# Start expert 0's output tiles before token selection ends, and rebuild the b2 bias as a split float32r matmul interleaved with experts 1 and 2

A Trainium2 kernel in raw Bass, reviewed for correctness before it was run.

## The reference

~~~python
import numpy as np
import jax
import jax.numpy as jnp
def _softmax(x, axis=-1):
    return jax.nn.softmax(x, axis=axis)
def _gelu(x):
    return jax.nn.gelu(x, approximate=True)
def _silu(x):
    return jax.nn.silu(x)
def _sigmoid(x):
    return jax.nn.sigmoid(x)
def _layernorm(x, axis=-1, eps=1e-05):
    m = jnp.mean(x, axis=axis, keepdims=True)
    v = jnp.var(x, axis=axis, keepdims=True)
    return (x - m) / jnp.sqrt(v + eps)
def _scatter_add(tgt, idx, src, axis=0):
    return tgt.at[idx].add(src)
def _segment_sum(src, seg, n):
    return jax.ops.segment_sum(src, seg, n)
kernel_name = 'mk_gnn_ffn_d1_gnn_r8_36d904'
def setup_inputs(seed: int=0):
    np.random.seed(seed)
    _w = jnp.asarray
    def _rec_inputs():
        import jax
        import jax.numpy as jnp
        _gk = jax.random.key(seed)
        x = -0.0002117 + 1 * jax.random.normal(jax.random.fold_in(_gk, 1), (1250, 512), jnp.float32)
        src = jax.random.randint(jax.random.fold_in(_gk, 2), (40000,), 0, 1250, jnp.int32)
        dst = jax.random.randint(jax.random.fold_in(_gk, 3), (40000,), 0, 1250, jnp.int32)
        _o = jnp.argsort(dst, stable=True)
        src = src[_o]
        dst = dst[_o]
        return (x, src, dst)
    x, src, dst = _rec_inputs()
    def _L0_gnn_setup():
        import jax, jax.numpy as jnp
        import numpy as np
        N_NODES = 6250
        N_EDGES = 50000
        IN_DIM = 512
        OUT_DIM = 512
        key = jax.random.key(seed)
        k1, k2, k3, k4 = jax.random.split(key, 4)
        x = jax.random.normal(k1, (N_NODES, IN_DIM), dtype=jnp.float32)
        edge_index = jax.random.randint(k2, (2, N_EDGES), 0, N_NODES, dtype=jnp.int64)
        W = jax.random.normal(k3, (OUT_DIM, IN_DIM), dtype=jnp.float32) / np.sqrt(IN_DIM)
        b = jax.random.normal(k4, (OUT_DIM,), dtype=jnp.float32) * 0.01
        return {'x': x, 'edge_index': edge_index, 'W': W, 'b': b}
    _L0_gnn_all = _L0_gnn_setup()
    _L0_gnn_in = {k: v for k, v in _L0_gnn_all.items() if k in ('W', 'b')}
    del _L0_gnn_all
    def _L0_ffn_setup():
        import jax, jax.numpy as jnp
        import numpy as np
        B, T, D = (4, 1024, 512)
        E, F, CAP = (8, 256, 512)
        key = jax.random.key(seed)
        ks = jax.random.split(key, 6)
        s = 0.02
        return {'x': jax.random.normal(ks[0], (B, T, D), dtype=jnp.float32), 'Wr': jax.random.normal(ks[1], (D, E), dtype=jnp.float32) * s, 'W1': jax.random.normal(ks[2], (E, D, F), dtype=jnp.float32) * s, 'b1': jax.random.normal(ks[3], (E, F), dtype=jnp.float32) * s, 'W2': jax.random.normal(ks[4], (E, F, D), dtype=jnp.float32) * s, 'b2': jax.random.normal(ks[5], (E, D), dtype=jnp.float32) * s}
    _L0_ffn_all = _L0_ffn_setup()
    _L0_ffn_in = {k: v for k, v in _L0_ffn_all.items() if k in ('Wr', 'W1', 'b1', 'W2', 'b2')}
    del _L0_ffn_all
    return {'x': x, 'src': src, 'dst': dst, 'L0_gnn_W': _L0_gnn_in['W'], 'L0_gnn_b': _L0_gnn_in['b'], 'L0_ffn_Wr': _L0_ffn_in['Wr'], 'L0_ffn_W1': _L0_ffn_in['W1'], 'L0_ffn_b1': _L0_ffn_in['b1'], 'L0_ffn_W2': _L0_ffn_in['W2'], 'L0_ffn_b2': _L0_ffn_in['b2']}
def reference(x, src, dst, L0_gnn_W, L0_gnn_b, L0_ffn_Wr, L0_ffn_W1, L0_ffn_b1, L0_ffn_W2, L0_ffn_b2):
    import jax
    import jax.numpy as jnp
    def _L0_gnn_ref(x, edge_index, W, b):
        import jax, jax.numpy as jnp
        import numpy as np
        N_NODES = 6250
        N_EDGES = 50000
        IN_DIM = 512
        OUT_DIM = 512
        n = x.shape[0]
        loops = jnp.arange(n, dtype=edge_index.dtype)
        row = jnp.concatenate([edge_index[0], loops])
        col = jnp.concatenate([edge_index[1], loops])
        deg = jax.ops.segment_sum(jnp.ones(row.shape[0], dtype=x.dtype), row, num_segments=n)
        dis = jax.lax.rsqrt(deg)
        norm = dis[row] * dis[col]
        h = x @ W.T + b
        out = jax.ops.segment_sum(norm[:, None] * h[row], col, num_segments=n)
        return jax.nn.relu(out)
    def _L0_ffn_ref(x, Wr, W1, b1, W2, b2):
        import jax, jax.numpy as jnp
        import numpy as np
        B, T, D = (4, 1024, 512)
        E, F, CAP = (8, 256, 512)
        Bb, Tt, Dd = x.shape
        N = Bb * Tt
        C = min(CAP, N)
        x_flat = x.reshape(N, Dd)
        logits = x_flat @ Wr
        probs = jax.nn.softmax(logits, axis=0)
        vals, idx = jax.lax.top_k(probs.T, C)
        selected = x_flat[idx]
        h = jax.nn.gelu(jnp.einsum('ecd,edf->ecf', selected, W1) + b1[:, None, :], approximate=False)
        out_e = jnp.einsum('ecf,efd->ecd', h, W2) + b2[:, None, :]
        weighted = vals[..., None] * out_e
        output = jnp.zeros_like(x_flat).at[idx.reshape(-1)].add(weighted.reshape(-1, Dd))
        return output.reshape(Bb, Tt, Dd)
    edge_index = jnp.stack([src, dst])
    x = x + _L0_gnn_ref(_layernorm(x, axis=-1), edge_index, L0_gnn_W, L0_gnn_b)
    x = x + _L0_ffn_ref(_layernorm(x, axis=-1)[None], L0_ffn_Wr, L0_ffn_W1, L0_ffn_b1, L0_ffn_W2, L0_ffn_b2)[0]
    return x
_drawn_inputs = setup_inputs
def setup_inputs(seed=0):
    import zlib
    import numpy as np
    out = dict(_drawn_inputs(seed))
    spreads = {}
    factors = {'L0_gnn_b': 8.0,
     'L0_ffn_Wr': 8.0,
     'L0_ffn_W1': 8.0,
     'L0_ffn_b1': 52.506,
     'L0_ffn_W2': 8.0,
     'L0_ffn_b2': 64.0}
    for name, (base, spread) in spreads.items():
        noise = np.random.default_rng([zlib.crc32(name.encode()), seed]).standard_normal(out[name].shape)
        drawn = base * np.exp(spread * noise) if base else spread * noise
        out[name] = jnp.asarray(drawn.astype(out[name].dtype))
    for name, factor in factors.items():
        out[name] = (out[name] * factor).astype(out[name].dtype)
    return out
~~~

## The kernel before

This version passed the check below.

Parts that the change does not touch are left out, as marked.

~~~python
from contextlib import ExitStack
import numpy as np
import concourse.bass as bass
from concourse import mybir
ALU = mybir.AluOpType
ACT = mybir.ActivationFunctionType
AX = mybir.AxisListType
F32 = mybir.dt.float32
F32R = mybir.dt.float32r
F16 = mybir.dt.float16
I32 = mybir.dt.int32
P = 128
EPS = 1e-5
ROUND = 12582912.0
def gnn_ffn(nc, x, src, dst, gnn_W, gnn_b, Wr, W1, b1, W2, b2, out):
    N, D = x.shape
    E = src.shape[0]
    NX, _, F = W1.shape
    KC = D // P
    FC = F // P
    TP = 125
    T = N // TP
    CAP = min(512, N)
    ROW = E // TP
    WIN = 10
    NW = N // WIN
    HC = 3
    SLOT = HC * P
    NCH = NW * HC
    NB = 5
    WB = NW // NB
    CB = WB * HC
    GW = 5
    KEYS = WIN + 2
    NK = T * WIN
    SETS = [(0, 3), (3, 5)]
    NROOM = 272
    NPARTS = [(0, 2 * CB), (2 * CB, NROOM), (NROOM, NCH)]
    HSCALE = 16384.0
    G16 = 16
    ROUNDS = 7
    SPLIT = [(0, 120), (120, TP)]
    TG = [(0, 4), (4, 8), (8, 10)]
    assert T * TP == N and TP * ROW == E and NX * G16 == P and NW <= P and NB * WB == NW
    with ExitStack() as ctx:
        def sb(name, shape, dt):
            return ctx.enter_context(nc.sbuf_tensor(name, shape, dt))
        def sem(name):
            return ctx.enter_context(nc.semaphore(name))
        ident = sb("ident", [P, P], F32)
        ident16 = sb("ident16", [P, P], F16)
        ones = sb("ones", [P, P], F32)
        ones16 = sb("ones16", [P, P], F16)
        blk = sb("blk", [P, P], F32)
        win0 = sb("win0", [P, 1], F32)
        rowid = sb("rowid", [P, 1], F32)
        jcol = sb("jcol", [P, 3], F32)
        dst_e = sb("dst_e", [TP, ROW], I32)
        src_e = sb("src_e", [TP, ROW], I32)
        diag16 = sb("diag16", [TP, TP], F16)
        sm = sb("sm", [P, 16], F32)
        smi = sb("smi", [P, 4], I32)
        junk = sb("junk", [P, 1], F32)
        keyM = sb("keyM", [P, NCH + 1], F16)
        keyN = sb("keyN", [P, NCH + 1], F16)
        bn = sb("bn", [TP, T, 6], F32)
        mv = sb("mv", [TP, T, 2], F32)
        rstd = sb("rstd", [TP, 3, T], F32)
        nmr = sb("nmr", [TP, T], F32)
        wsc = sb("wsc", [P, 8, KC], F32)
        gb4 = sb("gb4", [KC, P], F32)
        degp = sb("degp", [TP, T, NB * 2], F32)
# ... lines 73 to 77 left out
        rs2 = sb("rs2", [TP, 4, T], F32)
        b1row = sb("b1row", [NX * FC, P], F32)
        b1col = sb("b1col", [P, NX * FC], F32)
        mx = sb("mx", [P, 8], F32)
        sel = sb("sel", [P, 16], F32)
# ... lines 83 to 96 left out
        AT = at("AT", [P, T, N + 6], F16, 0)
# ... lines 98 to 102 left out
        HB = at("HB", [TP, T, D], F32, end("AT"))
        OHM = at("OHM", [P, P, NCH], F16, end("HB"))
        OHN = at("OHN", [P, NK, NROOM], F16, end("OHM"))
# ... lines 106 to 124 left out
        ohs = at("ohs", [TP, 2, P], F16, end("iota_n"))
        ohd = at("ohd", [TP, 2, N // 5], F16, end("ohs"))
        atp = at("atp", [TP, N // 5], F32, end("ohd"))
        assert end("AT2") <= room
        X1 = at("X1", [TP, T, D], F32, plan["OHM"][0])
        XTh = at("XTh", [P, KC, N], F32R, end("X1"))
        XTl = at("XTl", [P, KC, N], F32R, end("XTh"))
        xn2 = at("xn2", [TP, 2, D], F32, end("XTl"))
        WrN = at("WrN", [P, KC, NX], F32, end("xn2"))
        Wrh = at("Wrh", [P, KC, NX, G16], F32R, end("WrN"))
        Wrl = at("Wrl", [P, KC, NX, G16], F32R, end("Wrh"))
        LG = at("LG", [P, N], F32, end("Wrl"))
        b2z = at("b2z", [P, D], F32, end("LG"))
        W1n = at("W1n", [P, 2, KC, F], F32, end("b2z"))
        W2n = at("W2n", [P, 2, FC, D], F32, end("W1n"))
        assert end("W2n") <= plan["OHN"][0], (end("W2n"), plan["OHN"][0])
        W1h, W1l, W2h, W2l = [], [], [], []
        for n, off in enumerate((plan["HB"][0], plan["OHN"][0])):
            W1h.append(at(f"W1h{n}", [P, KC, F], F32R, off))
            W1l.append(at(f"W1l{n}", [P, KC, F], F32R, end(f"W1h{n}")))
            W2h.append(at(f"W2h{n}", [P, FC, D], F32R, end(f"W1l{n}")))
            W2l.append(at(f"W2l{n}", [P, FC, D], F32R, end(f"W2h{n}")))
        Hh = at("Hh", [P, 2, FC, N], F32R, 0)
        HG = at("HG", [P, 2, 512], F32, end("W2l0"))
        assert end("Hh") <= plan["HB"][0] and end("HG") <= plan["OHM"][0]
        Hl = at("Hl", [P, 2, FC, N], F32R, end("W2l1"))
        EX = at("EX", [P, N], F32, end("Hl"))
        GE = at("GE", [P, N], F32, end("EX"))
        assert end("GE") <= room
        CL = at("CL", [P, N], F32, end("Hh"))
        assert end("CL") <= plan["HB"][0]
        banks = [ctx.enter_context(nc.psum_tensor(f"bank{i}", [P, 512], F32)) for i in range(3)]
        TR = banks[0:2]
        psX = ctx.enter_context(nc.psum_tensor("psX", [P, 3, 512], F32))
        psY = ctx.enter_context(nc.psum_tensor("psY", [P, 2, 512], F32))
        H = [banks[2], psY[:, 0, :]]
        O4 = [banks[0], banks[1], banks[2], psY[:, 0, :]]
        psS = psY[:, 1, :]
        LP = [psX[:, 2, :], psY[:, 0, :], banks[2]]
        psS16 = psS.bitcast(F16)
        AB = [psX, psY]
        s_dst = sem("s_dst")
        s_x = [sem(f"s_x{i}") for i in range(5)]
        s_W = sem("s_W")
        s_gb = sem("s_gb")
        s_ident = sem("s_ident")
        s_const = sem("s_const")
        s_link = sem("s_link")
        s_diag = sem("s_diag")
        s_rowps = sem("s_rowps")
        s_rr = sem("s_rr")
        s_grow = sem("s_grow")
        s_start = sem("s_start")
# ... lines 178 to 227 left out
        s_xn2 = sem("s_xn2")
        s_tr2 = sem("s_tr2")
        s_hi2 = sem("s_hi2")
        s_lo2 = sem("s_lo2")
        s_Wr = sem("s_Wr")
        s_b1 = sem("s_b1")
        s_b2 = sem("s_b2")
        s_b2z = sem("s_b2z")
        s_b1T = sem("s_b1T")
        s_b1c = sem("s_b1c")
        s_wrs = sem("s_wrs")
        s_lgp = sem("s_lgp")
        s_lg = sem("s_lg")
        s_max = sem("s_max")
        s_exp = sem("s_exp")
        s_ind = sem("s_ind")
        s_m16 = sem("s_m16")
        s_w = sem("s_w")
        s_wT = sem("s_wT")
        s_wtok = sem("s_wtok")
        s_b2p = sem("s_b2p")
        s_b2a = sem("s_b2a")
        s_w1n = [sem("s_w1n0"), sem("s_w1n1")]
        s_w2n = [sem("s_w2n0"), sem("s_w2n1")]
        s_w1h = sem("s_w1h")
        s_w2h = sem("s_w2h")
        s_w1l = sem("s_w1l")
        s_w2l = sem("s_w2l")
        s_mm1 = sem("s_mm1")
        s_gelu = sem("s_gelu")
        s_hh = sem("s_hh")
        s_hl = sem("s_hl")
        s_mm2 = sem("s_mm2")
        s_acc = sem("s_acc")
        s_out = sem("s_out")
        sets = len(SETS)
        PIECES = [(f, a, b) for a, b in ((0, 500), (500, 1000), (1000, N)) for f in range(FC)]
        TURNS = {2: {7: 0}, 3: {9: 1}, 4: {}, 5: {4: 2}, 6: {7: 3}, 7: {9: 4}, 8: {11: 5}, 10: {6: 6}}
        NP = len(PIECES)
# ... lines 267 to 272 left out
        def _(sp):
            for a, b in SPLIT:
                sp.dma_start(dst_e[a:b, :], dst_v[a:b, :]).then_inc(s_dst, 16)
            for i in range(5):
                if i == 1:
                    sp.wait_ge(s_grow, 16)
                for a, b in SPLIT:
                    sp.dma_start(HB[a:b, 2 * i:2 * i + 2, :], x_v[a:b, 2 * i:2 * i + 2, :]).then_inc(s_x[i], 16)
            for a, b in SPLIT:
                sp.dma_start(src_e[a:b, :], src_v[a:b, :]).then_inc(s_src, 16)
            sp.dma_start(b1row[:], b1.rearrange("e (f p) -> (e f) p", p=P)).then_inc(s_b1, 16)
            sp.wait_ge(s_counts, 1)
            for i in range(5):
                for a, b in SPLIT:
                    sp.dma_start(X1[a:b, 2 * i:2 * i + 2, :], x_v[a:b, 2 * i:2 * i + 2, :]).then_inc(s_x1[i], 16)
                if i == 0:
                    sp.dma_start(WrN[:], Wr.rearrange("(c p) e -> p c e", p=P)).then_inc(s_Wr, 16)
            for e in range(NX):
                if e >= 2:
                    sp.wait_ge(s_w1l, e - 1)
                    sp.wait_ge(s_w1h, e - 1)
                sp.dma_start(W1n[:, e % 2, :, :], W1[e].rearrange("(c p) f -> p c f", p=P)).then_inc(s_w1n[e % 2], 16)
                if e >= 2:
                    sp.wait_ge(s_w2l, e - 1)
                    sp.wait_ge(s_w2h, e - 1)
                sp.dma_start(W2n[:, e % 2, :, :], W2[e].rearrange("(c p) d -> p c d", p=P)).then_inc(s_w2n[e % 2], 16)
                if e == 0:
                    sp.wait_ge(s_b2z, 1)
                    sp.dma_start(b2z[0:P:G16, :], b2).then_inc(s_b2, 16)
            for i in range(5):
                sp.wait_ge(s_acc, (NX - 1) * T + 2 * i + 2)
                for a, b in SPLIT:
                    sp.dma_start(out_v[a:b, 2 * i:2 * i + 2, :], X1[a:b, 2 * i:2 * i + 2, :]).then_inc(s_out, 16)
            sp.wait_ge(s_out, 16 * 10)
            sp.wait_ge(s_src, 32)
        @block.gpsimd
        def _(pool):
            pool.memset(ident[:], 0.0).then_inc(s_ident, 1)
            pool.memset(ones16[:], 1.0).then_inc(s_const, 1)
            pool.wait_ge(s_ident, 1)
            pool.affine_select(out=ident[:], in_=ident[:], compare_op=ALU.not_equal, fill=1.0, base=0,
                               pattern=[[-1, P]], channel_multiplier=1).then_inc(s_ident, 1)
            pool.iota(win0[:], pattern=[[0, 1]], base=0, channel_multiplier=WIN,
                      allow_small_or_imprecise_dtypes=True).then_inc(s_const, 1)
            pool.memset(ones[:], 1.0).then_inc(s_const, 1)
            pool.memset(OHM[:, TP:P, :].rearrange("p a c -> p (a c)"), 0.0).then_inc(s_pad, 1)
            pool.wait_ge(s_rr, 1)
            pool.indirect_dma_start(out=grow[:], out_offset=None, in_=dst_v,
                                    in_offset=bass.IndirectOffsetOnAxis(ap=smi[0:TP, 0:1], axis=0)
                                    ).then_inc(s_grow, 16)
            pool.wait_ge(s_start, 1)
            for lst, to in ((dst, gd), (src, gs)):
                pool.indirect_dma_start(out=to[:], out_offset=None, in_=lst.rearrange("(a n) -> a n", a=1),
                                        in_offset=bass.IndirectOffsetOnAxis(ap=smi[0:NW, 1:2], axis=1)
                                        ).then_inc(s_gath, 16)
            pool.memset(blk[:], 1.0).then_inc(s_blk, 1)
            pool.iota(rowid[:], pattern=[[0, 1]], base=0, channel_multiplier=1,
                      allow_small_or_imprecise_dtypes=True).then_inc(s_blk, 1)
            blk_v = blk[:].rearrange("p (g j) -> p g j", j=G16)
            pool.wait_ge(s_blk, 2)
            pool.affine_select(out=blk_v, in_=blk_v, compare_op=ALU.is_ge, fill=0.0, base=0,
                               pattern=[[-G16, NX], [0, G16]], channel_multiplier=1).then_inc(s_blk, 1)
            pool.wait_ge(s_blk, 3)
            pool.affine_select(out=blk_v, in_=blk_v, compare_op=ALU.is_ge, fill=0.0, base=G16 - 1,
                               pattern=[[G16, NX], [0, G16]], channel_multiplier=-1).then_inc(s_blk, 1)
            for b in range(NB):
                pool.wait_ge(s_at, min(2 * b + 2, 2 * NB - 1))
                if b == NB - 1:
                    pool.wait_ge(s_at2, 1)
# ... lines 342 to 346 left out
            with pool.If(general):
                pool.iota(iota_n[:], pattern=[[1, N]], base=0, channel_multiplier=0,
                          allow_small_or_imprecise_dtypes=True).then_inc(s_giota, 1)
            pool.wait_ge(s_counts, 1)
            pool.memset(b2z[:], 0.0).then_inc(s_b2z, 1)
            def low(to, full, high, done):
                pool.tensor_tensor(to, full, high.bitcast(F32), ALU.subtract).then_inc(done, 1)
# ... lines 354 to 359 left out
            def low_w2(e):
                if e >= 2:
                    pool.wait_ge(s_mm2, T * (e - 1))
                pool.wait_ge(s_w2h, e + 1)
                pool.wait_ge(s_w2n[e % 2], 16 * (e // 2 + 1))
# ... lines 365 to 368 left out
            for e in range(NX):
                for i, (f, a, b) in enumerate(PIECES):
                    pool.wait_ge(s_hh, e * NP + i + 1)
                    if e >= 2:
                        pool.wait_ge(s_mm2, T * (e - 1))
                    low(Hl[:, e % 2, f, a:b], HG[:, i % 2, 0:b - a], Hh[:, e % 2, f, a:b], s_hl)
                if e + 1 < NX:
# ... lines 376 to 379 left out
        def _(act):
# ... lines 381 to 387 left out
            act.wait_ge(s_ssq, KC)
            act.activation(wsc[:, 1, :], wsc[:, 0, :], ACT.Sqrt, scale=float(D)).then_inc(s_wroot, 1)
            def root(g):
                act.wait_ge(s_var, g + 1)
                act.activation(rstd[:, 1, 2 * g:2 * g + 2], rstd[:, 0, 2 * g:2 * g + 2], ACT.Sqrt).then_inc(s_std, 1)
            def norm(t):
                act.wait_ge(s_nmr, t // 2 + 1)
                act.activation(HB[:, t, :], HB[:, t, :], ACT.Identity, bias=nmr[:, t:t + 1],
                               scale=rstd[:, 2, t:t + 1]).then_inc(s_xn, 1)
            def high_w(c):
                act.wait_ge(s_tr, c + 1)
                act.activation(WTh[:, c, :], TR[c % 2][:], ACT.Copy).then_inc(s_hi, 1)
            def high_x(t):
                act.wait_ge(s_tr, KC + t + 1)
                if t >= 2:
                    act.wait_ge(s_h, t - 1)
                act.activation(XNh[:, t % 2, :, :].rearrange("p a c -> p (a c)"), TR[t % 2][:, 0:KC * TP],
                               ACT.Copy).then_inc(s_hi, 1)
            def hidden(t):
                act.wait_ge(s_h, t + 1)
                act.activation(HB[:, t, :], H[t % 2][0:TP, :], ACT.Copy).then_inc(s_hb, 1)
            for g in range(3):
                root(g)
# ... lines 411 to 437 left out
            for t in range(T):
                act.activation(HDh[:, t, :], HB[:, t, :], ACT.Copy, scale=dis[:, 3, t:t + 1]).then_inc(s_hdh, 1)
            def high_w1(e):
                if e >= 2:
# ... lines 442 to 446 left out
                act.wait_ge(s_w1n[e % 2], 16 * (e // 2 + 1))
                act.activation(W1h[e % 2][:], W1n[:, e % 2, :, :], ACT.Copy).then_inc(s_w1h, 1)
            def high_w2(e):
                if e >= 2:
                    act.wait_ge(s_mm2, T * (e - 1))
                act.wait_ge(s_w2n[e % 2], 16 * (e // 2 + 1))
                act.activation(W2h[e % 2][:], W2n[:, e % 2, :, :], ACT.Copy).then_inc(s_w2h, 1)
            def root2(t):
                act.wait_ge(s_var2, t + 1)
                act.activation(rs2[:, 1, t:t + 1], rs2[:, 0, t:t + 1], ACT.Sqrt).then_inc(s_std2, 1)
            def norm2(t):
                act.wait_ge(s_nmr2, t + 1)
                if t >= 2:
                    act.wait_ge(s_tr2, t - 1)
                act.activation(xn2[:, t % 2, :], X1[:, t, :], ACT.Identity, bias=rs2[:, 3, t:t + 1],
                               scale=rs2[:, 2, t:t + 1]).then_inc(s_xn2, 1)
            def high_x2(t):
                act.wait_ge(s_tr2, t + 1)
                act.activation(XTh[:, :, t * TP:(t + 1) * TP],
                               TR[t % 2][:, 0:KC * TP].rearrange("p (c n) -> p c n", c=KC), ACT.Copy).then_inc(s_hi2, 1)
            for t in range(T):
                if t >= 2:
                    high_x2(t - 2)
                root2(t)
                norm2(t)
                if t == 4:
                    high_w1(0)
                if t == 5:
                    high_w2(0)
            high_x2(T - 2)
            high_x2(T - 1)
            for g, (t0, t1) in enumerate(TG):
                act.wait_ge(s_lgp, g + 1)
                act.activation(LG[:, t0 * TP:t1 * TP], LP[g][:, 0:(t1 - t0) * TP], ACT.Copy).then_inc(s_lg, 1)
            act.wait_ge(s_max, 1)
            act.activation(EX[:], LG[:], ACT.Exp, bias=sel[:, 1:2], accum_out=sel[:, 2:3]).then_inc(s_exp, 1)
            high_w1(1)
            act.wait_ge(s_b1c, 1)
            for e in range(NX):
                for i, (f, a, b) in enumerate(PIECES):
                    n = e * NP + i
                    act.wait_ge(s_mm1, n + 1)
                    if n >= 2:
                        act.wait_ge(s_hl, n - 1)
                    if e >= 2:
                        act.wait_ge(s_mm2, T * (e - 1))
                    act.activation(HG[:, i % 2, 0:b - a], psX[:, i % 3, 0:b - a], ACT.Gelu,
                                   bias=b1col[:, e * FC + f:e * FC + f + 1]).then_inc(s_gelu, 1)
                    act.wait_ge(s_gelu, n + 1)
                    act.activation(Hh[:, e % 2, f, a:b], HG[:, i % 2, 0:b - a], ACT.Copy).then_inc(s_hh, 1)
                if e + 1 < NX:
                    high_w2(e + 1)
                if e + 2 < NX:
                    high_w1(e + 2)
        @block.vector
        def _(dve):
            chain = [0]
            def link(ins):
                chain[0] += 1
                ins.then_inc(s_link, 1)
                dve.wait_ge(s_link, chain[0])
            dve.wait_ge(s_ident, 2)
            link(dve.tensor_copy(ident16[:], ident[:]))
            dve.wait_ge(s_dst, 32)
            dve.tensor_scalar(diag16[:], ident16[0:TP, 0:TP], dst_e[:, 0:1], None, ALU.mult).then_inc(s_diag, 1)
            def stats(t):
                dve.wait_ge(s_x[t // 2], 32)
                link(dve.bn_stats(bn[:, t, :], HB[:, t, :]))
                link(dve.bn_aggr(mv[:, t, :], bn[:, t, :]))
            def variances(g):
                a, b = 2 * g, 2 * g + 2
                dve.tensor_scalar(rstd[:, 0, a:b], mv[:, a:b, 1], EPS, None, ALU.add).then_inc(s_var, 1)
            def scales(g):
                a, b = 2 * g, 2 * g + 2
# ... lines 521 to 548 left out
            for c in range(KC):
                dve.tensor_scalar(Wn[:, c, :], Wn[:, c, :], wsc[:, 6, c:c + 1], None, ALU.mult).then_inc(s_wscale, 1)
            for c in range(KC):
                dve.tensor_scalar(dscale[:, 0, c, :], ident[:], wsc[:, 7, c:c + 1], None, ALU.mult)
# ... lines 553 to 565 left out
            link(dve.tensor_scalar(ek[:, 2, :], ek[:, 1, :], ROUND, -ROUND, ALU.add, ALU.add))
            dve.scalar_tensor_tensor(ek16[:, 0, :], ek[:, 2, :], -float(TP), gs[:], ALU.mult, ALU.add).then_inc(s_ek, 1)
            dve.scalar_tensor_tensor(ek16[:, 1, :], ek[:, 2, :], float(KEYS), ek[:, 0, :], ALU.mult,
                                     ALU.add).then_inc(s_ek, 1)
# ... lines 570 to 600 left out
            for j in range(TP):
                dve.tensor_scalar(OHM[:, j, :], keyM[:, 0:NCH], float(j), None, ALU.is_equal).then_inc(s_m, 1)
                aside(j)
            for n0, n1 in NPARTS:
# ... lines 605 to 627 left out
            dve.wait_ge(s_totps, 1)
            dve.tensor_scalar(flag[:, 0:1], psS[0:1, 0:1], float(E), None, ALU.not_equal).then_inc(s_flag, 1)
            dve.wait_ge(s_flag, 1)
            general = dve.value_load(flag[0:1, 0:1], min_val=0, max_val=1)
            with dve.If(general):
# ... lines 633 to 637 left out
                DC = N // 5
# ... lines 639 to 676 left out
            dve.wait_ge(s_droot, 1)
            dve.reciprocal(dis[:, 3, :], dis[:, 2, :]).then_inc(s_dis, 1)
            dve.wait_ge(s_dis, 1)
            for t in range(T):
                dve.wait_ge(s_hdh, t + 1)
                dve.scalar_tensor_tensor(HDl[:, t, :], HB[:, t, :], dis[:, 3, t:t + 1], HDh[:, t, :], ALU.mult,
                                         ALU.subtract).then_inc(s_hdl, 1)
            dve.wait_ge(s_Wr, 16)
            wide = WrN[:].unsqueeze(3).to_broadcast([P, KC, NX, G16])
            link(dve.tensor_copy(Wrh[:], wide))
            dve.tensor_tensor(Wrl[:], wide, Wrh[:].bitcast(F32), ALU.subtract).then_inc(s_wrs, 1)
            dve.wait_ge(s_blk, 2)
            link(dve.tensor_scalar(jcol[:, 1:2], rowid[:], 1.0 / G16, 0.5 / G16 - 0.5, ALU.mult, ALU.add))
            link(dve.tensor_scalar(jcol[:, 2:3], jcol[:, 1:2], ROUND, -ROUND, ALU.add, ALU.add))
            link(dve.scalar_tensor_tensor(jcol[:, 0:1], jcol[:, 2:3], -float(G16), rowid[:], ALU.mult, ALU.add))
            def low_x2(t):
                dve.wait_ge(s_hi2, t + 1)
                to = XTl[:, :, t * TP:(t + 1) * TP]
                dve.tensor_tensor(to, TR[t % 2][:, 0:KC * TP].rearrange("p (c n) -> p c n", c=KC),
                                  XTh[:, :, t * TP:(t + 1) * TP].bitcast(F32), ALU.subtract).then_inc(s_lo2, 1)
            for t in range(T):
                dve.wait_ge(s_agg, t + 1)
                dve.wait_ge(s_x1[t // 2], 32)
                if t >= 2:
                    dve.wait_ge(s_tr2, t - 1)
                tmp = xn2[:, t % 2, :]
                dve.scalar_tensor_tensor(tmp, H[t % 2][0:TP, :], 0.0, inv_bc[:], ALU.max, ALU.mult).then_inc(s_res, 1)
                dve.wait_ge(s_res, t + 1)
                link(dve.scalar_tensor_tensor(X1[:, t, :], tmp, dis[:, 3, t:t + 1], X1[:, t, :], ALU.mult, ALU.add))
                link(dve.bn_stats(bn2[:, t % 2, :], X1[:, t, :]))
                link(dve.bn_aggr(mv2[:, t, :], bn2[:, t % 2, :]))
                dve.tensor_scalar(rs2[:, 0, t:t + 1], mv2[:, t, 1:2], EPS, None, ALU.add).then_inc(s_var2, 1)
                if t >= 2:
                    low_x2(t - 2)
# ... lines 711 to 716 left out
            dve.wait_ge(s_b1T, 1)
            dve.tensor_copy(b1col[:], psS[:, 256:256 + NX * FC]).then_inc(s_b1c, 1)
            for g, (t0, t1) in enumerate(TG):
                dve.wait_ge(s_lg, g + 1)
# ... lines 721 to 725 left out
            link(dve.tensor_reduce(lows[:, 0, 0:1], mx[:, 4:4 + len(TG)], AX.X, ALU.min))
            dve.tensor_scalar(sel[:, 1:2], sel[:, 0:1], -1.0, None, ALU.mult).then_inc(s_max, 1)
            dve.tensor_tensor(sel[:, 3:4], sel[:, 0:1], lows[:, 0, 0:1], ALU.subtract)
            link(dve.scalar_tensor_tensor(sel[:, 4:5], lows[:, 0, 0:1], -1.0, sel[:, 0:1], ALU.mult, ALU.max))
# ... lines 730 to 732 left out
            for r in range(ROUNDS):
                link(dve.scalar_tensor_tensor(cnt[:, r, 0:1], jcol[:, 0:1], lows[:, r, 1:2], lows[:, r, 0:1], ALU.mult,
                                              ALU.add))
                link(dve.tensor_scalar(GE[:], LG[:], cnt[:, r, 0:1], None, ALU.is_ge, ALU.add, accum_out=cnt[:, r, 1:2]))
                dve.tensor_scalar(cnt[:, r, 2:3], cnt[:, r, 1:2], float(CAP), -1.0 / G16, ALU.is_ge,
                                  ALU.add).then_inc(s_ind, 1)
                link(dve.tensor_scalar(lows[:, r + 1, 1:2], lows[:, r, 1:2], 1.0 / G16, None, ALU.mult))
                dve.wait_ge(s_m16, r + 1)
                link(dve.scalar_tensor_tensor(lows[:, r + 1, 0:1], psS[:, 300 + r:301 + r], lows[:, r, 1:2],
                                              lows[:, r, 0:1], ALU.mult, ALU.add))
            low_t, step = lows[:, ROUNDS, 0:1], lows[:, ROUNDS - 1, 1:2]
            link(dve.scalar_tensor_tensor(sel[:, 10:11], low_t, -1.0, low_t, ALU.mult, ALU.max))
            link(dve.scalar_tensor_tensor(sel[:, 11:12], sel[:, 10:11], 1.2e-7, low_t, ALU.mult, ALU.add))
            link(dve.scalar_tensor_tensor(sel[:, 6:7], step, 2.0, sel[:, 11:12], ALU.mult, ALU.add))
            link(dve.tensor_scalar(GE[:], LG[:], sel[:, 6:7], None, ALU.is_ge, ALU.add, accum_out=sel[:, 7:8]))
            link(dve.scalar_tensor_tensor(CL[:], LG[:], low_t, GE[:], ALU.is_ge, ALU.subtract))
            link(dve.tensor_scalar(sel[:, 8:9], sel[:, 7:8], -1.0, float(CAP), ALU.mult, ALU.add))
            dve.wait_ge(s_exp, 1)
            link(dve.tensor_tensor_scan(LG[:], CL[:], CL[:], 0.0, ALU.add, ALU.bypass))
            link(dve.scalar_tensor_tensor(LG[:], LG[:], sel[:, 8:9], CL[:], ALU.is_le, ALU.mult))
            link(dve.tensor_tensor(LG[:], LG[:], GE[:], ALU.add))
            link(dve.reciprocal(sel[:, 9:10], sel[:, 2:3]))
            dve.scalar_tensor_tensor(EX[:], EX[:], sel[:, 9:10], LG[:], ALU.mult, ALU.mult).then_inc(s_w, 1)
            for g, (t0, t1) in enumerate(TG):
                dve.wait_ge(s_wT, g + 1)
                dve.tensor_copy(wtok[:, t0:t1, :],
                                O4[g][0:TP, 0:(t1 - t0) * P].rearrange("p (t e j) -> p t e j", e=NX, j=G16)[:, :, :, 0]
                                ).then_inc(s_wtok, 1)
            for t in range(T):
                dve.wait_ge(s_b2p, t + 1)
                dve.tensor_tensor(X1[:, t, :], X1[:, t, :], O4[t % 4][0:TP, :], ALU.add).then_inc(s_b2a, 1)
            dve.wait_ge(s_wtok, 3)
            dve.wait_ge(s_b2a, T)
            for e in range(NX):
                for t in range(T):
                    n = e * T + t
                    dve.wait_ge(s_mm2, n + 1)
                    if e >= 1:
                        dve.wait_ge(s_acc, n - T + 1)
                    dve.scalar_tensor_tensor(X1[:, t, :], O4[n % 4][0:TP, :], wtok[:, t, e:e + 1], X1[:, t, :],
                                             ALU.mult, ALU.add).then_inc(s_acc, 1)
        @block.tensor
        def _(pe):
            pe.wait_ge(s_diag, 1)
            pe.wait_ge(s_const, 1)
            pe.matmul(psS[0:TP, 0:TP], ones16[0:TP, 0:TP], diag16[:], start=True, stop=True).then_inc(s_rowps, 1)
            pe.wait_ge(s_gb, 16)
            pe.wait_ge(s_ident, 2)
            pe.wait_ge(s_rr, 1)
            pe.transpose(psS[:, 256:256 + KC], gb4[:], ident[0:KC, 0:KC]).then_inc(s_gbT, 1)
            for c in range(KC):
                if c == 2:
                    pe.wait_ge(s_ek, 2)
                    for k in range(2):
                        for h in range(HC):
                            to = (k * HC + h) * (NW + 1)
                            last = pe.transpose(psS16[:, to:to + NW], ek16[:, k, h * P:(h + 1) * P],
# ... lines 790 to 793 left out
                for o in range(KC):
                    pe.wait_ge(s_wscale, o + 1)
                    last = pe.transpose(TR[c % 2][:, o * P:(o + 1) * P], Wn[:, o, c * P:(c + 1) * P], ident[:])
                last.then_inc(s_tr, 1)
            pe.wait_ge(s_wscale, KC + 1)
# ... lines 799 to 846 left out
            pe.wait_ge(s_tot, 1)
            pe.matmul(psS[0:1, 0:1], tot[:, 0:1], ones[0:TP, 0:1], start=True, stop=True).then_inc(s_totps, 1)
            pe.wait_ge(s_flag, 1)
            general = pe.value_load(flag[0:1, 0:1], min_val=0, max_val=1)
            with pe.If(general):
                DC = N // 5
                pe.matmul(psS[0:1, 0:1], tot[:, 0:1], ones[0:TP, 0:1], start=True, stop=True).then_inc(s_gmm, 1)
                with pe.Fori(0, T) as q:
                    with pe.Fori(0, 5) as d:
# ... lines 856 to 860 left out
                        pe.matmul(psS[0:TP, 0:DC], ohs[:, 1, 0:TP], ohd[:, 1, :], start=False, stop=False,
                                  skip_group_check=True).then_inc(s_gmm, 1)
                        with pe.Fori(1, ROW // 2) as c:
                            pe.wait_ge(s_goh, group * (ROW // 2) + c + 1)
                            pe.matmul(psS[0:TP, 0:DC], ohs[:, 0, 0:TP], ohd[:, 0, :], start=False, stop=False,
                                      skip_group_check=True)
                            pe.matmul(psS[0:TP, 0:DC], ohs[:, 1, 0:TP], ohd[:, 1, :], start=False, stop=False,
                                      skip_group_check=True).then_inc(s_gmm, 1)
            pe.wait_ge(s_counts, 1)
            pe.wait_ge(s_own, T)
            pe.wait_ge(s_b1, 16)
            pe.transpose(psS[:, 256:256 + NX * FC], b1row[:], ident[0:NX * FC, 0:NX * FC]).then_inc(s_b1T, 1)
            def aggregate(t):
                if t >= 2:
# ... lines 875 to 889 left out
            def turn2(t):
# ... lines 891 to 893 left out
                for c in range(KC):
                    last = pe.transpose(TR[t % 2][:, c * TP:(c + 1) * TP], xn2[:, t % 2, c * P:(c + 1) * P],
                                        ident[0:TP, 0:TP])
                last.then_inc(s_tr2, 1)
            def logits(g):
                t0, t1 = TG[g]
                pe.wait_ge(s_lo2, t1)
                pe.wait_ge(s_wrs, 1)
                if g:
# ... lines 903 to 909 left out
            def hidden_piece(e, i, rounds=()):
# ... lines 911 to 918 left out
                for k, (w, z) in enumerate(((W1h, XTh), (W1l, XTh), (W1h, XTl))):
                    for c in range(KC):
                        last = pe.matmul(psX[:, i % 3, 0:b - a], w[e % 2][:, c, f * P:(f + 1) * P],
                                         z[:, c, a:b], start=(k == 0 and c == 0), stop=(k == 2 and c == KC - 1))
                        if (k * KC + c) in rounds:
                            r = rounds[k * KC + c]
                            pe.wait_ge(s_ind, r + 1)
                            pe.matmul(psS[:, 300 + r:301 + r], blk[:], cnt[:, r, 2:3], start=True, stop=True
                                      ).then_inc(s_m16, 1)
                last.then_inc(s_mm1, 1)
            def hidden_layer(e):
                pe.wait_ge(s_w1l, e + 1)
                for i in range(NP):
                    hidden_piece(e, i)
            for t in range(T):
                aggregate(t)
                if t >= 2:
                    turn2(t - 2)
            logits(0)
            turn2(T - 2)
            hidden_piece(0, 0)
            turn2(T - 1)
            logits(1)
            logits(2)
            def output_layer(e):
                pe.wait_ge(s_w2l, e + 1)
                pe.wait_ge(s_hl, NP * (e + 1))
                for t in range(T):
                    n = e * T + t
                    if n >= 4:
                        pe.wait_ge(s_acc, n - 3)
                    for k, (z, w) in enumerate(((Hh, W2h), (Hl, W2h), (Hh, W2l))):
                        for f in range(FC):
                            last = pe.matmul(O4[n % 4][0:TP, :], z[:, e % 2, f, t * TP:(t + 1) * TP],
                                             w[e % 2][:, f, :], start=(k == 0 and f == 0), stop=(k == 2 and f == FC - 1))
                    last.then_inc(s_mm2, 1)
            pe.wait_ge(s_blk, 4)
            for n in range(1, 2 * NP):
                if n == NP:
                    pe.wait_ge(s_w1l, 2)
                hidden_piece(n // NP, n % NP, TURNS.get(n, {}))
            pe.wait_ge(s_w, 1)
            for g, (t0, t1) in enumerate(TG):
                for t in range(t0, t1):
                    last = pe.transpose(O4[g][0:TP, (t - t0) * P:(t - t0 + 1) * P], EX[:, t * TP:(t + 1) * TP], ident[:])
                last.then_inc(s_wT, 1)
            pe.wait_ge(s_b2, 16)
            pe.wait_ge(s_wtok, 3)
            for t in range(T):
                if t >= 4:
                    pe.wait_ge(s_b2a, t - 3)
                pe.matmul(O4[t % 4][0:TP, :], EX[:, t * TP:(t + 1) * TP], b2z[:], start=True, stop=True).then_inc(s_b2p, 1)
            pe.wait_ge(s_b2a, T)
            for e in range(NX):
                output_layer(e)
                if e + 2 < NX:
                    hidden_layer(e + 2)
_INS = ['x', 'src', 'dst', 'L0_gnn_W', 'L0_gnn_b', 'L0_ffn_Wr', 'L0_ffn_W1', 'L0_ffn_b1', 'L0_ffn_W2', 'L0_ffn_b2']
def kernel(**inputs):
    import concourse.bacc as _bacc
    from concourse.bass_utils import run_bass_kernel_spmd as _run
    nc = _bacc.Bacc("TRN2", target_bir_lowering=False, num_devices=1)
    arrays, args = {}, []
    for name in _INS:
        a = np.ascontiguousarray(inputs[name])
        arrays[f"in_{name}"] = a
        args.append(nc.dram_tensor(f"in_{name}", a.shape, mybir.dt.from_np(a.dtype), kind="ExternalInput").ap())
    args.append(nc.dram_tensor("out", inputs["x"].shape, F32, kind="ExternalOutput").ap())
    gnn_ffn(nc, *args)
    return _run(nc, [arrays], core_ids=[0]).results[0]["out"]
~~~

## The change

The first `NU = 5` output tiles of expert 0 do not depend on the routing weights, so PE computes them while VectorE still finishes the top-k selection. ScalarE parks them in the SBUF tile `U`, and VectorE scales them later. The full-fp32 bias matmul is replaced by one float32r matmul per token tile: rows j = 0, 1, 2 of each expert's 16-row group carry high×high, low×high and high×low, selected by the masks in `jm`. The ten bias matmuls and adds are spread over the odd tiles of experts 1 and 2 through the `psB` bank. `GE` and `CL` shrink to fp16, `GE` to make room for `U`.

~~~diff
--- before.py
+++ after.py
@@ -39,8 +39,9 @@
     HSCALE = 16384.0
     G16 = 16
     ROUNDS = 7
     SPLIT = [(0, 120), (120, TP)]
+    NU = 5
     TG = [(0, 4), (4, 8), (8, 10)]
     assert T * TP == N and TP * ROW == E and NX * G16 == P and NW <= P and NB * WB == NW
     with ExitStack() as ctx:
         def sb(name, shape, dt):
@@ -53,8 +54,9 @@
         ones16 = sb("ones16", [P, P], F16)
         blk = sb("blk", [P, P], F32)
         win0 = sb("win0", [P, 1], F32)
         rowid = sb("rowid", [P, 1], F32)
+        jm = sb("jm", [P, 4], F32)
         jcol = sb("jcol", [P, 3], F32)
         dst_e = sb("dst_e", [TP, ROW], I32)
         src_e = sb("src_e", [TP, ROW], I32)
         diag16 = sb("diag16", [TP, TP], F16)
@@ -148,18 +150,25 @@
         HG = at("HG", [P, 2, 512], F32, end("W2l0"))
         assert end("Hh") <= plan["HB"][0] and end("HG") <= plan["OHM"][0]
         Hl = at("Hl", [P, 2, FC, N], F32R, end("W2l1"))
         EX = at("EX", [P, N], F32, end("Hl"))
-        GE = at("GE", [P, N], F32, end("EX"))
-        assert end("GE") <= room
-        CL = at("CL", [P, N], F32, end("Hh"))
-        assert end("CL") <= plan["HB"][0]
+        GE = at("GE", [P, N], F16, end("EX"))
+        U = at("U", [TP, NU, D], F32, end("GE"))
+        assert end("U") <= room, (end("U"), room)
+        CL = at("CL", [P, N], F16, end("Hh"))
+        EXh = at("EXh", [P, N], F32R, end("Hh"))
+        assert end("EXh") <= plan["HB"][0]
+        EXm = at("EXm", [P, N], F32R, plan["LG"][0])
+        b2h = at("b2h", [P, D], F32R, plan["xn2"][0])
+        b2m = at("b2m", [P, D], F32R, end("b2h"))
+        assert end("b2m") <= end("xn2")
         banks = [ctx.enter_context(nc.psum_tensor(f"bank{i}", [P, 512], F32)) for i in range(3)]
         TR = banks[0:2]
         psX = ctx.enter_context(nc.psum_tensor("psX", [P, 3, 512], F32))
         psY = ctx.enter_context(nc.psum_tensor("psY", [P, 2, 512], F32))
         H = [banks[2], psY[:, 0, :]]
         O4 = [banks[0], banks[1], banks[2], psY[:, 0, :]]
+        psB = psY[0:TP, 1, :]
         psS = psY[:, 1, :]
         LP = [psX[:, 2, :], psY[:, 0, :], banks[2]]
         psS16 = psS.bitcast(F16)
         AB = [psX, psY]
@@ -246,8 +255,15 @@
         s_wT = sem("s_wT")
         s_wtok = sem("s_wtok")
         s_b2p = sem("s_b2p")
         s_b2a = sem("s_b2a")
+        s_b2h = sem("s_b2h")
+        s_b2m = sem("s_b2m")
+        s_exm = sem("s_exm")
+        s_exh = sem("s_exh")
+        s_wx = sem("s_wx")
+        s_u = sem("s_u")
+        s_jm = sem("s_jm")
         s_w1n = [sem("s_w1n0"), sem("s_w1n1")]
         s_w2n = [sem("s_w2n0"), sem("s_w2n1")]
         s_w1h = sem("s_w1h")
         s_w2h = sem("s_w2h")
@@ -297,9 +313,10 @@
                     sp.wait_ge(s_w2h, e - 1)
                 sp.dma_start(W2n[:, e % 2, :, :], W2[e].rearrange("(c p) d -> p c d", p=P)).then_inc(s_w2n[e % 2], 16)
                 if e == 0:
                     sp.wait_ge(s_b2z, 1)
-                    sp.dma_start(b2z[0:P:G16, :], b2).then_inc(s_b2, 16)
+                    for j in range(3):
+                        sp.dma_start(b2z[j:P:G16, :], b2).then_inc(s_b2, 16)
             for i in range(5):
                 sp.wait_ge(s_acc, (NX - 1) * T + 2 * i + 2)
                 for a, b in SPLIT:
                     sp.dma_start(out_v[a:b, 2 * i:2 * i + 2, :], X1[a:b, 2 * i:2 * i + 2, :]).then_inc(s_out, 16)
@@ -480,8 +497,14 @@
                 act.activation(LG[:, t0 * TP:t1 * TP], LP[g][:, 0:(t1 - t0) * TP], ACT.Copy).then_inc(s_lg, 1)
             act.wait_ge(s_max, 1)
             act.activation(EX[:], LG[:], ACT.Exp, bias=sel[:, 1:2], accum_out=sel[:, 2:3]).then_inc(s_exp, 1)
             high_w1(1)
+            act.wait_ge(s_b2, 48)
+            act.wait_ge(s_tr2, T)
+            act.wait_ge(s_jm, 1)
+            act.activation(b2h[:], b2z[:], ACT.Copy).then_inc(s_b2h, 1)
+            act.wait_ge(s_b2h, 1)
+            act.activation(b2z[:], b2z[:], ACT.Copy, scale=jm[:, 2:3]).then_inc(s_b2h, 1)
             act.wait_ge(s_b1c, 1)
             for e in range(NX):
                 for i, (f, a, b) in enumerate(PIECES):
                     n = e * NP + i
@@ -493,8 +516,15 @@
                     act.activation(HG[:, i % 2, 0:b - a], psX[:, i % 3, 0:b - a], ACT.Gelu,
                                    bias=b1col[:, e * FC + f:e * FC + f + 1]).then_inc(s_gelu, 1)
                     act.wait_ge(s_gelu, n + 1)
                     act.activation(Hh[:, e % 2, f, a:b], HG[:, i % 2, 0:b - a], ACT.Copy).then_inc(s_hh, 1)
+                if e == 1:
+                    for t in range(NU):
+                        act.wait_ge(s_mm2, t + 1)
+                        act.activation(U[:, t, :], O4[t % 4][0:TP, :], ACT.Copy).then_inc(s_u, 1)
+                    act.wait_ge(s_w, 1)
+                    act.activation(EXh[:], EX[:], ACT.Copy).then_inc(s_exh, 1)
+                    act.activation(LG[:], EX[:], ACT.Copy, scale=jm[:, 0:1]).then_inc(s_exh, 1)
                 if e + 1 < NX:
                     high_w2(e + 1)
                 if e + 2 < NX:
                     high_w1(e + 2)
@@ -688,8 +718,12 @@
             dve.wait_ge(s_blk, 2)
             link(dve.tensor_scalar(jcol[:, 1:2], rowid[:], 1.0 / G16, 0.5 / G16 - 0.5, ALU.mult, ALU.add))
             link(dve.tensor_scalar(jcol[:, 2:3], jcol[:, 1:2], ROUND, -ROUND, ALU.add, ALU.add))
             link(dve.scalar_tensor_tensor(jcol[:, 0:1], jcol[:, 2:3], -float(G16), rowid[:], ALU.mult, ALU.add))
+            for j in range(2):
+                link(dve.tensor_scalar(jm[:, 2 * j:2 * j + 1], jcol[:, 0:1], float(j + 1), None, ALU.is_equal))
+                last = dve.tensor_scalar(jm[:, 2 * j + 1:2 * j + 2], jm[:, 2 * j:2 * j + 1], -2.0, 1.0, ALU.mult, ALU.add)
+            last.then_inc(s_jm, 1)
             def low_x2(t):
                 dve.wait_ge(s_hi2, t + 1)
                 to = XTl[:, :, t * TP:(t + 1) * TP]
                 dve.tensor_tensor(to, TR[t % 2][:, 0:KC * TP].rearrange("p (c n) -> p c n", c=KC),
@@ -755,23 +789,39 @@
             dve.scalar_tensor_tensor(EX[:], EX[:], sel[:, 9:10], LG[:], ALU.mult, ALU.mult).then_inc(s_w, 1)
             for g, (t0, t1) in enumerate(TG):
                 dve.wait_ge(s_wT, g + 1)
                 dve.tensor_copy(wtok[:, t0:t1, :],
-                                O4[g][0:TP, 0:(t1 - t0) * P].rearrange("p (t e j) -> p t e j", e=NX, j=G16)[:, :, :, 0]
-                                ).then_inc(s_wtok, 1)
-            for t in range(T):
-                dve.wait_ge(s_b2p, t + 1)
-                dve.tensor_tensor(X1[:, t, :], X1[:, t, :], O4[t % 4][0:TP, :], ALU.add).then_inc(s_b2a, 1)
+                                O4[g + 1][0:TP, 0:(t1 - t0) * P].rearrange("p (t e j) -> p t e j", e=NX,
+                                                                           j=G16)[:, :, :, 0]).then_inc(s_wtok, 1)
+            dve.wait_ge(s_b2h, 2)
+            dve.scalar_tensor_tensor(b2m[:], b2h[:].bitcast(F32), jm[:, 3:4], b2z[:], ALU.mult, ALU.add
+                                     ).then_inc(s_b2m, 1)
             dve.wait_ge(s_wtok, 3)
-            dve.wait_ge(s_b2a, T)
             for e in range(NX):
                 for t in range(T):
                     n = e * T + t
-                    dve.wait_ge(s_mm2, n + 1)
+                    if n < NU:
+                        dve.wait_ge(s_u, n + 1)
+                    else:
+                        dve.wait_ge(s_mm2, n + 1)
                     if e >= 1:
                         dve.wait_ge(s_acc, n - T + 1)
-                    dve.scalar_tensor_tensor(X1[:, t, :], O4[n % 4][0:TP, :], wtok[:, t, e:e + 1], X1[:, t, :],
+                    if e == 2:
+                        dve.wait_ge(s_b2a, t // 2 + 1)
+                    elif e == 3:
+                        dve.wait_ge(s_b2a, T)
+                    res = U[:, t, :] if n < NU else O4[n % 4][0:TP, :]
+                    dve.scalar_tensor_tensor(X1[:, t, :], res, wtok[:, t, e:e + 1], X1[:, t, :],
                                              ALU.mult, ALU.add).then_inc(s_acc, 1)
+                    if n == NU - 1:
+                        dve.wait_ge(s_exh, 2)
+                        dve.scalar_tensor_tensor(EXm[:], EXh[:].bitcast(F32), jm[:, 1:2], LG[:], ALU.mult, ALU.add
+                                                 ).then_inc(s_exm, 1)
+                    if e in (1, 2) and t % 2 == 1:
+                        k = (e - 1) * T // 2 + t // 2
+                        dve.wait_ge(s_b2p, k + 1)
+                        dve.wait_ge(s_acc, e * T + min(k, t) + 1 if k <= t else (e - 1) * T + k + 1)
+                        dve.tensor_tensor(X1[:, k, :], X1[:, k, :], psB, ALU.add).then_inc(s_b2a, 1)
         @block.tensor
         def _(pe):
             pe.wait_ge(s_diag, 1)
             pe.wait_ge(s_const, 1)
@@ -939,39 +989,48 @@
             hidden_piece(0, 0)
             turn2(T - 1)
             logits(1)
             logits(2)
-            def output_layer(e):
+            def output_layer(e, t0=0, t1=T):
                 pe.wait_ge(s_w2l, e + 1)
                 pe.wait_ge(s_hl, NP * (e + 1))
-                for t in range(T):
+                for t in range(t0, t1):
                     n = e * T + t
-                    if n >= 4:
+                    if 4 <= n < NU:
+                        pe.wait_ge(s_u, n - 3)
+                    elif n == NU:
+                        pe.wait_ge(s_u, NU)
+                        pe.wait_ge(s_wtok, 3)
+                    elif n >= NU + 4:
                         pe.wait_ge(s_acc, n - 3)
                     for k, (z, w) in enumerate(((Hh, W2h), (Hl, W2h), (Hh, W2l))):
                         for f in range(FC):
                             last = pe.matmul(O4[n % 4][0:TP, :], z[:, e % 2, f, t * TP:(t + 1) * TP],
                                              w[e % 2][:, f, :], start=(k == 0 and f == 0), stop=(k == 2 and f == FC - 1))
                     last.then_inc(s_mm2, 1)
+                    if e in (1, 2) and t % 2 == 1:
+                        k = (e - 1) * T // 2 + t // 2
+                        if k == 0:
+                            pe.wait_ge(s_exm, 1)
+                            pe.wait_ge(s_b2m, 1)
+                        else:
+                            pe.wait_ge(s_b2a, k)
+                        pe.matmul(psB, EXm[:, k * TP:(k + 1) * TP], b2m[:], start=True, stop=True).then_inc(s_b2p, 1)
             pe.wait_ge(s_blk, 4)
             for n in range(1, 2 * NP):
                 if n == NP:
                     pe.wait_ge(s_w1l, 2)
                 hidden_piece(n // NP, n % NP, TURNS.get(n, {}))
+            output_layer(0, 0, NU)
             pe.wait_ge(s_w, 1)
             for g, (t0, t1) in enumerate(TG):
+                pe.wait_ge(s_u, g + 2)
                 for t in range(t0, t1):
-                    last = pe.transpose(O4[g][0:TP, (t - t0) * P:(t - t0 + 1) * P], EX[:, t * TP:(t + 1) * TP], ident[:])
+                    last = pe.transpose(O4[g + 1][0:TP, (t - t0) * P:(t - t0 + 1) * P], EX[:, t * TP:(t + 1) * TP],
+                                        ident[:])
                 last.then_inc(s_wT, 1)
-            pe.wait_ge(s_b2, 16)
-            pe.wait_ge(s_wtok, 3)
-            for t in range(T):
-                if t >= 4:
-                    pe.wait_ge(s_b2a, t - 3)
-                pe.matmul(O4[t % 4][0:TP, :], EX[:, t * TP:(t + 1) * TP], b2z[:], start=True, stop=True).then_inc(s_b2p, 1)
-            pe.wait_ge(s_b2a, T)
             for e in range(NX):
-                output_layer(e)
+                output_layer(e, 0 if e else NU)
                 if e + 2 < NX:
                     hidden_layer(e + 2)
 _INS = ['x', 'src', 'dst', 'L0_gnn_W', 'L0_gnn_b', 'L0_ffn_Wr', 'L0_ffn_W1', 'L0_ffn_b1', 'L0_ffn_W2', 'L0_ffn_b2']
 def kernel(**inputs):
~~~

## The check

The check is the build for the chip, then a run in the instruction-level simulator with its race detector on. The run must end, and the outputs must be finite and agree with the reference within bounds. The ways it can end:

A. it passes
B. a data race: two accesses to the same memory (SBUF, PSUM or DRAM) that nothing orders, a PSUM bank conflict among them
C. a semaphore race: a wait that different increments can meet, or an increment or clear that is not ordered with a wait and can change what the wait sees
D. deadlock or hang: instructions wait on each other for ever, whether the build finds the cycle, the simulator stops, or the run times out
E. NaN or inf turns up in an output or on the way
F. wrong values: finite, but they differ from the reference by more than the check allows
G. a read of memory that was never written or still holds another tile's data, or an access out of bounds
H. the build refuses the kernel: no space, an operand or instruction that the hardware rules do not allow, or a check of the builder such as low-precision accumulation
I. the chip stops the program with an error

## The review, before the run

**Space.** With the visible sizes, AT ends at 25120, HB at 45632, OHM at 141632 and OHN at 196032. Hl ends at 178016, EX at 183048, the fp16 `GE` at 185604 and `U` at 195904, below OHN's end. `EXh` ends at 25032, below HB. `b2h` and `b2m` fill `xn2` exactly. `jm` adds 16 bytes; `room` itself is not shown.

**Early output tiles.** `output_layer(0, 0, NU)` no longer waits on `s_w`. The old readers of its banks are still covered. TR is covered by `s_lo2` in `logits`. LP[1] and LP[2] are covered because PE waits `s_ind` up to 7, and VectorE raises it only after `s_lg` reaches 3. Tile 4 reuses O4[0] after `s_u` ≥ 1. The transposes into O4[g+1] wait `s_u` ≥ g+2. Tile 5 waits `s_u` ≥ 5 and `s_wtok` ≥ 3, tile 8 needs only `s_u` ≥ 5, and tile 9 waits `s_acc` ≥ 6. Safe.

**Deadlock.** ScalarE copies `U` after expert 1's pieces. PE has issued all 12 pieces before it needs `s_u`. VectorE's `s_exh` wait at n = 4 depends only on `s_w` and the `U` copies. No cycle.

**Bias operands.** `s_b2` reaches 48 from three DMAs. `b2h` overwrites `xn2` after `s_tr2` ≥ T. `EXh` over `CL`, and the new `LG`, follow `s_w`. `EXm` over `LG` follows `s_exh` ≥ 2. For j = 0, 1, 2 the products are hi·hi, lo·hi and hi·lo; rows with j ≥ 3 of `b2m` are zero. Numerics are sound. 0/1 values are exact in fp16, and the counts go to fp32 outputs.

**psB.** It shares `psS`, whose last reads precede `s_w`. Matmul k waits `s_b2a` ≥ k, and the add waits `s_b2p` ≥ k+1. Safe.

**X1, the least trusted place.** Bias k and expert accumulations both read and write `X1[:, k, :]` on VectorE. The kernel orders such pairs by semaphore everywhere, even ten instructions apart: `dve.wait_ge(s_acc, n - T + 1)`. The Trainium skill's page "VectorE: DVE Perf Modes" says that program order on this engine does not make a read after write safe.

The accumulate-then-bias direction is right. For e = 1 the wait is T+k+1. For e = 2 it is T+k+1, and 30 at k = 9.

The bias-then-accumulate direction for expert 2 is `dve.wait_ge(s_b2a, t // 2 + 1)`. Tile t needs bias t finished, so for t ≤ 8 the count must be t+1. The code waits for 1, 1, 2, 2, 3, 3, 4, 4, 5. Some gaps close indirectly, because PE waits `s_b2a` ≥ k before bias matmul k and VectorE then waits `s_b2p` ≥ k+1:

- Tiles 0 to 3: `s_b2p` ≥ 5 at (1,9) implies biases 0–3.
- Tile 4: `s_b2p` ≥ 6 at (2,1) implies bias 4.
- Tiles 5 and 6: the waits at (2,3) and (2,5) imply biases 5 and 6.
- Tile 7: bias 7 is issued at (2,5). PE waits `s_b2a` ≥ 8 only after matmul (2,7), so `s_mm2` ≥ 28 does not carry it, and the explicit wait is 4. Unordered.
- Tile 8: bias 8 is issued at (2,7), directly before accumulation (2,8). `s_mm2` ≥ 29 implies only biases 0–7, and the explicit wait is 5 where 9 is needed. Unordered.

Accumulations (2,7) and (2,8) therefore read and rewrite `X1[:, 7, :]` and `X1[:, 8, :]` with nothing ordering them after the bias write. A count of `T // 2 + t // 2` would match the biases already issued. Expert 3's `s_b2a` ≥ T comes too late. Values in an in-order simulation would likely still be right, so the race detector is what should object.

A 0.14, B 0.75, C 0.02, D 0.02, E 0.01, F 0.02, G 0.01, H 0.03, I 0.00

Forecast: B.

## The result

The version failed with a data race.

~~~text
RaceCondition: Single-core race (core 0)
READ(X1_77) without proper synchronization with prior op WRITE(X1_77) which is DVE instruction #729, but this READ is only synchronized with DVE instructions through #726.
Prior Instruction I-2291 : DVE TensorTensor wait:S[s_acc]>=18 out=[dt.float32@X1_77_set+3584:[[5120, 125], [1, 512]]] in=[dt.float32@X1_77_set+3584:[[5120, 125], [1, 512]], dt.float32@psY_set+512:[[1024, 125], [1, 512]]] op=AluOpType.add  update:S[s_b2a]++1
Current Instruction I-2299 : DVE TensorScalarPtr wait:S[s_b2a]>=4 out=[dt.float32@X1_77_set+3584:[[5120, 125], [1, 512]]] in=[dt.float32@psY_set:[[1024, 125], [1, 512]], dt.float32@wtok_set+58:[[80, 125], [1, 1]], dt.float32@X1_77_set+3584:[[5120, 125], [1, 512]]] op0=AluOpType.mult reverse0=False op1=AluOpType.add reverse1=False apply_transpose=False is_tensor_scalar_addr=False is_scalar_tensor_tensor=True is_tensor_tensor_scan=False negate_second_output=False  update:S[s_acc]++1
~~~

## The repair

A later version passed the same check. Against the failing version:

~~~diff
--- before.py
+++ after.py
@@ -800,32 +800,32 @@
                 for t in range(T):
                     n = e * T + t
                     if n < NU:
                         dve.wait_ge(s_u, n + 1)
                     else:
                         dve.wait_ge(s_mm2, n + 1)
                     if e >= 1:
                         dve.wait_ge(s_acc, n - T + 1)
                     if e == 2:
-                        dve.wait_ge(s_b2a, t // 2 + 1)
+                        dve.wait_ge(s_b2a, min(t + 1, T - 1))
                     elif e == 3:
                         dve.wait_ge(s_b2a, T)
                     res = U[:, t, :] if n < NU else O4[n % 4][0:TP, :]
                     dve.scalar_tensor_tensor(X1[:, t, :], res, wtok[:, t, e:e + 1], X1[:, t, :],
                                              ALU.mult, ALU.add).then_inc(s_acc, 1)
                     if n == NU - 1:
                         dve.wait_ge(s_exh, 2)
                         dve.scalar_tensor_tensor(EXm[:], EXh[:].bitcast(F32), jm[:, 1:2], LG[:], ALU.mult, ALU.add
                                                  ).then_inc(s_exm, 1)
                     if e in (1, 2) and t % 2 == 1:
                         k = (e - 1) * T // 2 + t // 2
                         dve.wait_ge(s_b2p, k + 1)
-                        dve.wait_ge(s_acc, e * T + min(k, t) + 1 if k <= t else (e - 1) * T + k + 1)
+                        dve.wait_ge(s_acc, e * T + k + 1 if k <= t else (e - 1) * T + k + 1)
                         dve.tensor_tensor(X1[:, k, :], X1[:, k, :], psB, ALU.add).then_inc(s_b2a, 1)
         @block.tensor
         def _(pe):
             pe.wait_ge(s_diag, 1)
             pe.wait_ge(s_const, 1)
             pe.matmul(psS[0:TP, 0:TP], ones16[0:TP, 0:TP], diag16[:], start=True, stop=True).then_inc(s_rowps, 1)
             pe.wait_ge(s_gb, 16)
             pe.wait_ge(s_ident, 2)
             pe.wait_ge(s_rr, 1)
~~~

## Which parts matter

Each of these was run through the same check:

- only the part of the repair at lines 809 to 809 (from `dve.wait_ge(s_b2a, t // 2 + 1)`) of the failing version: passed the check
- only the part of the repair at lines 822 to 822 (from `dve.wait_ge(s_acc, e * T + min(k, t) + 1 if k <= t else (e - 1) * T + `) of the failing version: failed with a data race, as before

## Why

**The two instructions.** The offset +3584 is 7 × 512, so both touch `X1[:, 7, :]`.

- The prior one is a TensorTensor add from `psY_set+512`, which is `psB`. It is the bias add with k = 7. From `k = (e - 1) * T // 2 + t // 2` with T = 10, k = 7 comes at e = 2, t = 5. There k > t, so its wait is (e − 1)·T + k + 1 = 18, as printed.
- The current one reads `wtok_set+58`, and 58 = 7 × 8 + 2, so it is tile 7 of expert 2. It reads `psY_set`, which is O4[3], and n = 27 gives 27 % 4 = 3. Its wait of 4 is 7 // 2 + 1.

**The fault.** The line at fault is `dve.wait_ge(s_b2a, t // 2 + 1)`. The bias add of tile t raises `s_b2a` to t + 1, so expert 2's accumulation into tile t needs t + 1 for t ≤ 8. The line asks for 1, 1, 2, 2, 3, 3, 4, 4, 5.

The other waits hide the shortfall for the early tiles. Before the matmul of bias k, for k ≥ 1, PE runs `pe.wait_ge(s_b2a, k)`. Before the add of bias k, VectorE runs `dve.wait_ge(s_b2p, k + 1)`. So once VectorE is past the wait for bias k, biases 0 to k − 1 are known to be complete. The waits at (1,9), (2,1), (2,3) and (2,5) thus come in time for expert 2's tiles 0 to 3, 4, 5 and 6; the last of them covers biases 0 to 6.

Bias 7 itself is issued at (2,5). PE asks for `s_b2a` ≥ 8 only after the matmuls of (2,7). The accumulation at (2,7) waits `s_mm2` ≥ 28, so that later PE wait cannot help it. Nothing orders it after the write of bias 7.

The message's "only synchronized with DVE instructions through #726" agrees with this if the numbering skips waits: #729 is bias 7, #728 and #727 are the accumulations of (2,5) and (2,4), and #726 is bias 6. That reading of the numbers is inferred.

**Tile 8.** By the same count it is also open. Bias 8 is issued at (2,7), directly before the accumulation of (2,8). `s_mm2` ≥ 29 carries only biases 0 to 7, and the explicit wait is 5 where 9 is needed. The tool names only tile 7, so tile 8 rests on the code.

**The repair.** `min(t + 1, T - 1)` asks for exactly t + 1 on tiles 0 to 8, so each accumulation waits for the completion of its own tile's bias add. This is a real ordering and does not merely silence the check. It cannot stall on itself: 5 + t // 2 bias adds precede (2, t) on the same queue, which is 8 at t = 7 and 9 at t = 8. At t = 9 the cap keeps the wait at 9, because bias 9 is issued only after that accumulation. A wait of 10 there would hold VectorE on an increment that it makes later itself.

The other changed line replaces `min(k, t)` by `k` in the branch taken only when k ≤ t, where the two are equal. It changes no value.

The part runs agree. The `s_b2a` line alone passed, and the `s_acc` line alone failed with a data race as before.

**Not settled.** The evidence does not show whether the simulated values were wrong. Nor does it show a report for tile 8.

## On a chip

Harm is possible but not shown for this kernel: the Trainium skill's page "VectorE: DVE Perf Modes" measured stale reads between two consecutive Vector ops with no semaphore, and found that one intervening op removes them. The reported pair on tile 7 has the accumulation of (2,6) between its two ops, while the pair on tile 8 is adjacent. There a stale read would lose part of the bias. But the tile copy measured on that page read only the writer's tail, whereas this accumulation reads the same 512 columns from the first one on, and the wait on `s_mm2` may delay it as well. Nothing shown settles whether it would read stale values.

## The review in hindsight

The review named the fault, the tile and the letter. The deciding step was to list what each tile needs against what the line gives ("The code waits for 1, 1, 2, 2, 3, 3, 4, 4, 5"). It did not stop at that list, which would have accused tiles 1 to 6 wrongly. It then followed the indirect path through `s_b2p` and PE's `s_b2a` wait, and found that it carries biases 0 to 6 but not bias 7: "`s_mm2` ≥ 28 does not carry it, and the explicit wait is 4."

The tool's report is that pair, down to the wait of 4. The review also cleared the opposite direction, accumulate then bias, where the repair's second line indeed changes no value. Its suggested count `T // 2 + t // 2` gives at least t + 1 on tiles 0 to 8 and never exceeds the adds already issued. It would therefore order the same pairs, but it is not run. Its finding on tile 8 follows from the code and has no tool message to confirm it.

## What to carry to other kernels

When a second stream of in-place updates is interleaved with a first on the same buffer, tabulate for every trip the semaphore count that the next toucher needs, the count that it waits for, and the count already issued on its queue. A wait below the first number needs another ordering shown for that trip, and where the waiting engine raises the semaphore itself, the wait must not exceed the third. Waits on other engines can cover a weak count for most trips and stop covering it on the last few, so follow the table to the end of the loop. On VectorE, being on the same engine is not an ordering: the detector refused a VectorE read after a VectorE write, and a skill page measured stale reads between adjacent ones.
